# A change to a kernel

A Trainium2 kernel in raw Bass. Each change is traced through the code before it is run; then its result is given, and at the end why.

## The inputs

The reference program's inputs, by name, type and shape:

~~~text
x: float32 [32, 64, 128]
ctx_1024: float32 [32, 1601, 128]
L0_xattn_qkv_w: float32 [384, 128]
L0_xattn_qkv_b: float32 [384]
L0_xattn_sa_out_w: float32 [128, 128]
L0_xattn_sa_out_b: float32 [128]
L0_xattn_in_proj_w: float32 [384, 128]
L0_xattn_in_proj_b: float32 [384]
L0_xattn_mha_out_w: float32 [128, 128]
L0_xattn_mha_out_b: float32 [128]
L0_xattn_lin1_w: float32 [512, 128]
L0_xattn_lin1_b: float32 [512]
L0_xattn_lin2_w: float32 [128, 512]
L0_xattn_lin2_b: float32 [128]
L0_xattn_ln1_g: float32 [128]
L0_xattn_ln1_b: float32 [128]
L0_xattn_ln2_g: float32 [128]
L0_xattn_ln2_b: float32 [128]
L0_xattn_ln3_g: float32 [128]
L0_xattn_ln3_b: float32 [128]
L0_attn_wq: float32 [128, 128]
L0_attn_w_down: float32 [128, 64]
L0_attn_wk_up: float32 [64, 128]
L0_attn_wv_up: float32 [64, 128]
L0_attn_wo: float32 [128, 128]
L0_ffn_gate_weight: float32 [32, 128]
L0_ffn_e_score_correction_bias: float32 [32]
L0_ffn_experts_gate_up: float32 [32, 128, 128]
L0_ffn_experts_down: float32 [32, 128, 64]
L0_ffn_shared_gate_w: float32 [128, 128]
L0_ffn_shared_up_w: float32 [128, 128]
L0_ffn_shared_down_w: float32 [128, 128]
L1_xattn_W_Q: float32 [128, 128]
L1_xattn_b_Q: float32 [128]
L1_xattn_W_K: float32 [128, 128]
L1_xattn_b_K: float32 [128]
L1_xattn_W_V: float32 [128, 128]
L1_xattn_b_V: float32 [128]
L1_xattn_W_O: float32 [128, 128]
L1_xattn_b_O: float32 [128]
L1_attn_Wq: float32 [128, 128]
L1_attn_bq: float32 [128]
L1_attn_Wk: float32 [128, 128]
L1_attn_bk: float32 [128]
L1_attn_Wv: float32 [128, 128]
L1_attn_bv: float32 [128]
L1_attn_Wo: float32 [128, 128]
L1_attn_bo: float32 [128]
L1_attn_Ws1: float32 [128, 64]
L1_attn_bs1: float32 [64]
L1_attn_Ws2: float32 [64, 1]
L1_attn_bs2: float32 [1]
L1_ffn_W_in: float32 [2040, 128]
L1_ffn_b_in: float32 [2040]
L1_ffn_W_out: float32 [128, 2040]
~~~

## The kernel

This version passes the check below. Parts that the changes do not touch are left out, as marked.

~~~python
from contextlib import ExitStack
import numpy as np
import concourse.bass as bass
from concourse import mybir
ALU = mybir.AluOpType
ACT = mybir.ActivationFunctionType
AX = mybir.AxisListType
F32 = mybir.dt.float32
BF16 = mybir.dt.bfloat16
B, S, D, NK = 32, 64, 128, 1601
N = B * S
CH = 512
NC = N // CH
# ... lines 14 to 18 left out
TREES, NODES, INNER, LEAVES = 8, 255, 127, 128
FF = 512
SEL_K = 16
RAW = 96
ROWS = 98
HALF = 50
PAD = 9
TILE = 128
KTILES = [(t * TILE, min(TILE, NK - t * TILE)) for t in range(-(-NK // TILE))]
BIG = 3e38
SLOTS = 4
# ... lines 30 to 37 stand in the diff
        self.d = D // heads
        self.hg = heads // 4
        self.W = heads * S
# ... lines 41 to 45 left out
        col = 0
# ... lines 47 to 56 left out
        self.rows = self.pair * (self.d + 1)
        self.tiles = KTILES if cross else [(0, S)]
        per_exp = 1024 // self.W
# ... lines 60 to 79 stand in the diff
    def number_jobs(self):
        self.job_at, self.filled, self.freed, self.owner = {}, {}, {}, []
        count = {"act": 0, "dve": 0}
# ... lines 83 to 91 left out
        for b, kind, n in ((0, "K", 4), (0, "V", 4), (1, "K", 4), (0, "M", len(self.mjobs)), (0, "R", 1)):
            for j in range(n):
                number(b, kind, j)
        for b in range(B):
            for kind, j in self.order:
                if kind in AHEAD:
# ... lines 98 to 106 stand in the diff
    def emptied_before(self, job):
        need = {}
        for at in self.job_at[job]:
            if at >= self.work_banks:
# ... lines 111 to 114 left out
XA0 = Attention("xa0", 8, True)
SA0 = Attention("sa0", 16, False, masked=True, values_k=64)
XA1 = Attention("xa1", 16, True)
# ... lines 118 to 131 left out
W_COLS = _o
# ... lines 133 to 143 left out
def kernel_body(nc, xT, ctxT, wpack, bpack, experts, picks, trees, outT):
    ROUTED = nc.dram_tensor("routed", (E, N), F32, kind="Internal").ap()
    ctx = ExitStack()
    with ctx:
        def sb(name, shape, dt):
            return ctx.enter_context(nc.sbuf_tensor(name, shape, dt))
        sems = {}
        def sem(name):
            if name not in sems:
                sems[name] = ctx.enter_context(nc.semaphore(name))
            return sems[name]
        ps = ctx.enter_context(nc.psum_tensor("ps", [128, 8, 512], F32))
        W = sb("W", [128, W_COLS], F32)
        WB = sb("WB", [128, B_COLS], BF16)
        X = sb("X", [128, N], F32)
        T = sb("T", [128, N], F32)
        ABO = sb("ABO", [128, 8192], F32)
        A = ABO[:, 0:N]
        Bt = ABO[:, N:2 * N]
        C = sb("C", [128, N], F32)
        QS = sb("QS", [128, 4, N], BF16)
# ... lines 165 to 170 stand in the diff
        QW = sb("QW", [128, 8, 8 * S], BF16)
        HM = sb("HM", [128, 2], BF16)
        Pb = sb("Pb", [128, 4, 1024], F32)
        VS = sb("VS", [128, 2, 8 * 3 * PAD], F32)
        OE = sb("OE", [128, 2, 4 * S], F32)
        BV = sb("BV", [128, 4], F32)
        MX = sb("MX", [128, 2, 32], F32)
        MG = sb("MG", [128, 2, 8], F32)
        MH = sb("MH", [128, 2, 16, 2], BF16)
# ... lines 180 to 185 left out
        def w(name, a=0, b=None, rows=128):
            o, n = W_AT[name]
            return W[0:rows, o + a:o + (n if b is None else b)]
        def wb(name, rows=128):
            o, n = B_AT[name]
            return WB[0:rows, o:o + n]
        def bias(name, rows=128):
# ... lines 193 to 210 left out
        def layernorm(role, eng, call, src, dst, ready, gain=None, shift=None, banks_ready=None):
# ... lines 212 to 279 left out
            if role == "dve":
# ... lines 281 to 286 left out
                dve_reciprocal(2)
                dve_scale(0)
                dve_reciprocal(3)
# ... lines 290 to 304 stand in the diff
            if role == "sp" or role == "act" and by_act:
                eng.wait_ge(done[0], done[1] + NC - 1)
                for g in by_act if role == "act" else [g for g in range(4) if g not in by_act]:
                    for h in range(2):
                        row, c0 = 64 * h, 32 * g + 16 * h
                        if kind == "q":
                            pair = parts[c0:c0 + 16, 0:1, :].broadcast_to([16, 2, N])
                        else:
                            pair = parts[c0:c0 + 16, :, :]
                        eng.dma_start(stacked[row:row + 32, g, :], pair).then_inc(stacked_s, 16)
                        eng.dma_start(stacked[row + 34:row + 50, g, :], parts[c0:c0 + 16, order[2], :]).then_inc(stacked_s, 16)
            return stacked_s, (call + 1) * 16 * 16
        def project_split(role, eng, call, weights, bname, ready, parts, bank=lo_bank):
            pe_s, hi_s, lo_s = sem("proj_sum"), sem("proj_hi"), sem("proj_lo")
            n = call * NC
            for c in range(NC):
# ... lines 321 to 323 left out
                if role == "act":
                    eng.wait_ge(pe_s, n + c + 1)
                    nc.scalar.activation(ck(parts[:, 0, :], c), bank(c), ACT.Identity,
                                         bias=bias(bname)).then_inc(hi_s, 1)
                if role == "dve":
                    eng.wait_ge(hi_s, n + c + 1)
# ... lines 330 to 335 stand in the diff
        def cross_attention(role, eng, att, part, bname, inputs_ready=None, banks_ready=None):
# ... lines 337 to 343 stand in the diff
            scores, exps, pv, oev, own = (sem(f"cross_{k}") for k in ("scores", "exps", "pv", "oev", "own"))
# ... lines 345 to 364 stand in the diff
            def banks_free(job):
                for by, count in att.emptied_before(job).items():
                    eng.wait_ge(freed[by], XA0.total[by] * past + count)
# ... lines 368 to 371 left out
            def unit(b, x):
                return b * NE + x
            def score_banks(b, x):
                first, last = sorted((2 * unit(b, x) + i) % att.score_banks for i in range(2))
                return ps[:, first:last + 1:last - first, :]
            def buffer(b, x):
                return unit(b, x) % 4
            def pe_keys(b, j):
# ... lines 380 to 445 stand in the diff
                    eng.wait_ge(*emptied((b, "V", 3), "act"))
                    if b:
                        eng.wait_ge(oev, items + b)
                    else:
                        eng.wait_ge(vones, 2 * past + 2)
                eng.wait_ge(exps, units + unit(b, x) + 1)
                for ti, tile in enumerate(att.exps[x]):
                    _, n = att.tiles[tile]
                    for r, quad, h0, nh, v0, oc in att.groups:
# ... lines 455 to 461 stand in the diff
            def pe_value_bias():
                for r, quad, h0, nh, v0, oc in att.groups:
                    m = nh * (att.d + 1)
                    mm = nc.tensor.matmul(ps[32 * quad:32 * quad + m, SUM, r:r + 1], w(f"{t}_vb", v0, v0 + m),
                                          w("mean", 0, 1), start=True, stop=True, skip_group_check=True,
                                          tile_position=(0, 32 * quad))
                mm.then_inc(bv_rows, 1)
            def pe_value_bias_out():
                eng.wait_ge(bv_cols, past + 1)
                for r in range(2):
                    mm = nc.tensor.matmul(ps[:, SUM, 8:9], w(f"{t}_o", r * D, (r + 1) * D), BV[:, r:r + 1],
                                          start=(r == 0), stop=(r == 1))
# ... lines 474 to 490 stand in the diff
            def act_values(b, j):
                job = (b, "V", j)
                if j == 0 and b >= 2:
                    eng.wait_ge(pv, units + (b - 1) * NE)
# ... lines 495 to 497 left out
                nc.scalar.activation(
                    V[0:n, b % 2, ts[0]:ts[0] + len(ts), 0:att.NV].rearrange("p t (h e) -> p t h e", h=att.H)[:, :, :, 0:att.d],
                    work(job)[0:n, 0:len(ts) * D].rearrange("p (t h e) -> p t h e", t=len(ts), h=att.H),
                    ACT.Copy).then_inc(freed["act"], 1)
            def act_output(b):
                eng.wait_ge(pv, units + (b + 1) * NE)
                if att.pair == 1:
                    nc.scalar.activation(Oall[:, b, :], ps[:, SUM, 0:att.NO], ACT.Copy).then_inc(oev, 1)
                else:
                    if b >= 2:
                        eng.wait_ge(own, 3 * (b - 1))
                    nc.scalar.activation(OE[:, b % 2, :], ps[:, SUM, 0:2 * att.NO], ACT.Copy).then_inc(oev, 1)
            def pool_own(b):
# ... lines 511 to 515 left out
                eng.wait_ge(oev, items + b + 1)
                nc.gpsimd.tensor_tensor(out, both[:, :, 0, :], mine[0], ALU.mult).then_inc(own, 1)
# ... lines 518 to 528 stand in the diff
                eng.wait_ge(*emptied(job, "act"))
                nc.vector.scalar_tensor_tensor(keys(b)[:, 1, c0:c0 + n], work(job)[:, 0:n], bias(f"bk{t[-1]}"),
                                               keys(b)[:, 0, c0:c0 + n], ALU.add, ALU.subtract).then_inc(freed["dve"], 1)
            def dve_maxima(b, j):
                job = (b, "M", j)
                g, c0, n = att.mjobs[j]
                eng.wait_ge(*filled_with(job))
                if j == 0 and b >= 2:
                    eng.wait_ge(negm, items + b - 1)
                first, last = att.banks(job)[0], att.banks(job)[-1]
# ... lines 539 to 556 stand in the diff
                nc.vector.scalar_tensor_tensor(MH[:, b % 2, 0:att.units, 0], top, -2.0, top, ALU.mult, ALU.add).then_inc(mx, 1)
                eng.wait_ge(mx, 2 * items + 2 * b + 2)
                nc.vector.scalar_tensor_tensor(MH[:, b % 2, 0:att.units, 1], top, -1.0, MH[:, b % 2, 0:att.units, 0],
                                               ALU.mult, ALU.subtract).then_inc(negm, 1)
# ... lines 561 to 578 stand in the diff
                else:
                    eng.wait_ge(*filled_with((b - 3, "V", len(att.vjobs) - 1)))
                eng.dma_start(context(b), ctxT[b]).then_inc(s_ctx[b % 3], 16)
            def sp_stack(b):
# ... lines 583 to 599 stand in the diff
                        pe_keys(0, j)
                    if role == "act":
                        act_keys(0, j)
                    if role == "dve":
                        dve_keys_low(0, j)
                if role == "sp":
# ... lines 606 to 612 stand in the diff
                    pe_values(0, j)
                pe_value_bias_out()
# ... lines 615 to 656 left out
            if role == "dve":
                eng.wait_ge(*banks_ready)
                nc.vector.memset(ps[:, SUM, :], 0.0).then_inc(ready, 1)
                eng.wait_ge(bv_rows, past + 1)
                nc.vector.tensor_copy(BV[:, 0:2], ps[:, SUM, 0:2]).then_inc(bv_cols, 1)
                eng.wait_ge(bv_out, past + 1)
                nc.vector.tensor_tensor(BV[:, 2:3], ps[:, SUM, 8:9], bias(bname), ALU.add)
                for j in range(4):
                    dve_keys_low(1, j)
# ... lines 666 to 697 stand in the diff
                if att.pair == 2:
                    pool_own(B - 1)
            if role == "sp":
# ... lines 701 to 709 left out
        def self_attention(role, eng, att, q_stacked, k_stacked, src, banks_ready):
            pairs, kk, rows = B // 2, att.values_k, HALF + 1
            past = 1 if att is SA1 else 0
            Oall = ABO[:, 0:B * att.NO].rearrange("p (b o) -> p b o", b=B)
            filled, mx, negm, qbuilt = (sem(f"self_{k}") for k in ("filled", "mx", "negm", "qbuilt"))
            scores, exps, pv, oev, ready = (sem(f"self_{k}") for k in ("scores", "exps", "pv", "oev", "ready"))
            freed = {"act": sem("self_freed_act"), "dve": sem("self_freed_dve")}
            before = pairs * past
            mask_rows = (sem("mask_rows"), 16 * (4 + 16 * past))
            half = [slice(64 * h, 64 * h + rows) for h in range(2)]
# ... lines 720 to 733 left out
            def work(job):
                return ps[:, 4 + (filled_at[job] - 1) % 4, :]
# ... lines 736 to 744 left out
            def queries(p, u):
                return QW[:, p % 4 * 2 + u, :]
# ... lines 747 to 750 left out
                nc.tensor.matmul(work(("V", p, 0))[:, 0:att.NV], src[0:kk, 2 * p * S:(2 * p + 2) * S],
                                 w(f"{att.name}_v", rows=kk), start=True, stop=True).then_inc(filled, 1)
            def pe_maxima(p):
# ... lines 754 to 756 left out
                for u in range(2):
                    for g in range(4):
                        for h in range(2):
                            mm = nc.tensor.matmul(work(("M", p, h))[:, (u * 4 + g) * S:(u * 4 + g + 1) * S],
                                                  queries(p, u)[half[h], g * 128:(g + 1) * 128],
                                                  KSA[half[h], g, tokens(p, u)], start=True, stop=True,
                                                  tile_position=(64 * h, 0))
                mm.then_inc(filled, 2)
            def pe_shift_rows(p):
                eng.wait_ge(negm, before + p + 1)
                for u in range(2):
                    bank_free(("R", p, u))
                    for g in range(4):
                        for h in range(2):
                            row = 32 + 64 * h
                            mm = nc.tensor.matmul(work(("R", p, u))[row:row + 2, g * 128:(g + 1) * 128],
                                                  MH[:, p % 2, h * 8 + u * 4 + g, :], wb("ident16"),
                                                  start=True, stop=True, tile_position=(0, row))
# ... lines 775 to 789 left out
            def pe_product(p):
# ... lines 791 to 796 left out
                for r, i, quad, head, v0, oc in att.products():
                    for u in range(2):
                        mm = nc.tensor.matmul(
# ... lines 800 to 803 left out
                            tile_position=(64 * u, 32 * quad))
# ... lines 805 to 836 left out
            def dve_shift(p):
# ... lines 838 to 841 left out
                top = MX[:, p % 2, 0:16]
# ... lines 843 to 846 left out
            def dve_shift_rows(p):
                eng.wait_ge(*filled_with(("R", p, 1)))
                nc.vector.tensor_copy(queries(p, 1)[96:98, :], work(("R", p, 1))[96:98, :]).then_inc(freed["dve"], 1)
            def pool_queries(p):
                if p >= 4:
                    eng.wait_ge(scores, before + p - 3)
                for u in range(2):
                    if before + p + u:
                        eng.wait_ge(qbuilt, 2 * before + 2 * p + u)
                    nc.gpsimd.tensor_tensor(
                        queries(p, u)[0:64 + rows, :].rearrange("p (g h q) -> p g h q", g=4, h=2),
                        QS[0:64 + rows, :, tokens(p, u)].unsqueeze(2).broadcast_to([64 + rows, 4, 2, S]),
                        HM[0:64 + rows, :].unsqueeze(1).unsqueeze(3).broadcast_to([64 + rows, 4, 2, S]), ALU.mult
                        ).then_inc(qbuilt, 1)
            if role == "pe":
# ... lines 862 to 868 stand in the diff
                pe_maxima(1)
                pe_shift_rows(0)
# ... lines 871 to 919 left out
        def attention_out(role, eng, att, call, wname, den, bname, dst, residual):
# ... lines 921 to 937 left out
            def part(c):
# ... lines 939 to 1230 left out
            def unit(sweep, item, cc):
                return (item + sweep * NI) * 2 + cc
# ... lines 1233 to 1560 left out
        def program(role, eng):
            first_w, stream, rest_w = sem("loaded_first"), sem("loaded_stream"), sem("loaded_rest")
            if role == "sp":
                eng.dma_start(W[:, 0:W_EARLY], wpack[:, 0:W_EARLY]).then_inc(first_w, 16)
                load_context(role, eng, XA0, 0)
                eng.dma_start(X[:, :], xT).then_inc(stream, 16)
                eng.dma_start(W[:, W_EARLY:], wpack[:, W_EARLY:]).then_inc(rest_w, 16)
                eng.dma_start(WB[:, :], bpack).then_inc(rest_w, 16)
                load_context(role, eng, XA0, 1)
            if role == "dve":
                nc.vector.memset(epst[:, :], EPS).then_inc(sem("eps_set"), 1)
                nc.vector.memset(HM[:, :], 0.0).then_inc(sem("half_zero"), 1)
# ... lines 1573 to 1580 stand in the diff
            keys_out = cross_attention(role, eng, XA0, "first", "bo0")
            if role == "pe":
                eng.wait_ge(stream, 16)
            s = layernorm(role, eng, 0, X, T, None, banks_ready=keys_out)
# ... lines 1585 to 1592 stand in the diff
            s = dense_ff(role, eng, s)
            s = layernorm(role, eng, 3, A, T, s, gain="g3", shift="b3")
            s = add_to_stream(role, eng, s)
            if role == "sp":
                eng.wait_ge(sem("cross_scores"), B * XA0.NE)
                for stacked, line in ((KSA, "krow"), (QS, "qrow")):
                    for row in (HALF, 64 + HALF):
                        eng.dma_start(stacked[row:row + 1, :, :].rearrange("a g (b q) -> a (g b) q", b=B),
                                      wb(line, rows=1).unsqueeze(1).broadcast_to([1, 4 * B, S])).then_inc(sem("mask_rows"), 16)
                eng.wait_ge(sem("half_zero"), 1)
                (hm2, _), (hm4, _) = B_AT["hm2"], B_AT["hm4"]
                for row in (0, 64):
# ... lines 1605 to 1614 stand in the diff
                for c in range(NC):
                    eng.wait_ge(s[0], s[1] + c)
                    nc.tensor.matmul(lo_bank(c)[0:64, :], w("down"), ck(T, c), start=True, stop=True).then_inc(lat_pe, 1)
            if role == "act":
                for c in range(NC):
# ... lines 1620 to 1626 stand in the diff
            s = attention_out(role, eng, SA0, 1, "sa0_o", "den16", None, X, X)
            s = layernorm(role, eng, 5, X, T, s)
            s = moe_stage(role, eng, s)
            if role == "pe":
                eng.wait_ge(s[0], NC)
            if role == "sp":
# ... lines 1633 to 1648 stand in the diff
            mask_dmas(role, eng, "act", [(1, HALF), (1, 64 + HALF), (0, 64 + HALF)])
            k_stacked = split_halves(role, eng, 1, k_lo, KSA, "k", (0, 1))
            self_attention(role, eng, SA1, q_stacked, k_stacked, T, (k_lo[0], k_lo[1] + NC - 1))
            s = attention_out(role, eng, SA1, 3, "sa1_o", "den16", "s_bo", X, X)
# ... lines 1653 to 1678 left out
    for r, quad, h0, nh, v0, oc in att.groups:
# ... lines 1680 to 1688 left out
    for r, quad, h0, nh, v0, oc in att.groups:
# ... lines 1690 to 1696 left out
    for r, quad, h0, nh, v0, oc in att.groups:
# ... lines 1698 to 1723 left out
    wp = np.zeros((128, W_COLS), z)
# ... lines 1725 to 1779 left out
    for r, quad, h0, nh, v0, oc in SA0.groups:
# ... lines 1781 to 1839 left out
    rows = np.arange(RAW) % 32
    for hg, dd in ((2, 16), (4, 8)):
        heads = (rows[:, None] // dd == np.arange(hg)[None, :]).astype(z)
# ... lines 1843 to 1852 left out
        args.append(nc.dram_tensor(name, a.shape, mybir.dt.from_np(a.dtype), kind="ExternalInput").ap())
# ... lines 1854 to 1857 left out
~~~

## The check

Each version is built for the chip and then run in the instruction-level simulator with its race detector on. The run must end, and the outputs must be finite and agree with the reference within bounds. A version can fail by a data race, a semaphore race, a deadlock, NaN or inf, wrong values, a read of memory that it has not written, or a refusal by the build. The simulator fills memory that was never written with NaN and refuses most reads of bytes that still belong to an earlier tile. The race detector takes semaphore waits and drains, with what follows from them, as order. Queue order serves between TensorE's matmuls and transposes, except in the row-tile case below; on another engine it does not order a compute instruction's write after an earlier compute instruction's read, whatever the distance. It also counts as data races, when nothing orders them, two engines on one PSUM bank and 32-partition quadrant, reads included; two matmuls from different row tiles of one tiling mode into one bank and quadrant; and two Pool instructions in which different Q7 cores both read or both write the same 16 partitions, the cores being counted from each operand's start partition. A wait on an engine's compute instruction covers its earlier compute instructions. Most reads of SBUF or PSUM bytes last written under another tensor's name are refused, padding included.

## Change 1, to the kernel above

~~~diff
--- before.py
+++ after.py
@@ -30,8 +30,7 @@
 ORDERS = {
     16: ("M0 K0 K1 H0 H1 P-1 S0 M1 K2 K3 S1 H2 H3 V0 M2 S2 V1 M3 S3 M4 P0 M5 S4 P1 M6 S5 M7 P2 M8 S6 M9 P3 P4 S7 "
          "M10 P5 M11 S8 M12 P6 P7 M13 S9 V2 M14 S10 M15 P8 P9 S11 V3 P10 R0 P11 S12 "),
-    8: ("P-1 M0 M1 K0 K1 K2 H0 K3 V0 H1 H2 H3 M2 S0 M3 V1 M4 S1 M5 S2 M6 M7 M8 P0 P1 M9 S3 M10 M11 S4 M12 V2 M13 "
-         "S5 M14 S6 V3 M15 P2 P3 P4 R0 P5 ")}
+    8: ("M0 M1 S0 P-1 K0 H0 K1 K2 K3 S1 H1 H2 H3 V0 V1 M2 S2 P0 M3 P1 M4 S3 V2 M5 S4 M6 P2 M7 S5 V3 P3 P4 P5 R0 S6 ")}
 class Attention:
     def __init__(self, name, heads, cross, masked=False, values_k=D):
         self.name, self.H, self.cross, self.masked, self.values_k = name, heads, cross, masked, values_k
@@ -60,20 +59,22 @@
         self.exps = [list(range(i, min(i + per_exp, len(self.tiles)))) for i in range(0, len(self.tiles), per_exp)]
         self.NE = len(self.exps)
         self.units = heads // 2
-        self.halved = heads == 16
+        self.single = cross and heads == 8
         q4 = 402
         self.kchunks = [(c * q4, min(q4, NK - c * q4)) for c in range(4)] if cross else []
         self.vjobs = [list(range(i, min(i + 4, len(self.tiles)))) for i in range(0, len(self.tiles), 4)]
-        self.mjobs = [(u, c0, n) for u in range(4) for c0, n in self.kchunks]
+        self.mjobs = [(u, c0, n) for u in range(2 if self.single else 4) for c0, n in self.kchunks]
         self.scale = 1.0 / float(np.sqrt(self.d))
         if cross:
-            self.score_banks, self.sum_bank, self.work_banks = (3, 3, 4) if self.halved else (4, 4, 3)
-            self.stacks = 16 if self.halved else 12
+            self.score_banks, self.sum_bank, self.work_banks = 3, 3, 4
+            self.stacks = 8
             self.order = [(t[0], int(t[1:])) for t in ORDERS[heads].split()]
             self.number_jobs()
             self.late = sum(1 for kind, j in self.order if kind == "P" and j < 0)
     def columns(self, head):
-        return (head // 2 % 2 * 8 + head // 4 * 2 + head % 2) * S if self.halved else head * S
+        return (head // 2 % 2 * 8 + head // 4 * 2 + head % 2) * S
+    def probabilities(self, head, ti):
+        return head % 2 * 512 + ti * 256 + head // 2 * S if self.single else self.columns(head)
     def products(self):
         return [(r, i, quad, h0 + i, v0 + i * (self.d + 1) + h0 // 2 * PAD, r * S)
                 for r in range(2) for i in range(self.pair) for gr, quad, h0, nh, v0, oc in self.groups if gr == r]
@@ -98,9 +99,9 @@
                     number(b + AHEAD[kind], kind, j)
         self.total = dict(count)
     def banks_of(self, job):
-        return 2 if job[1] == "M" and self.halved else 1
+        return 2 if job[1] == "M" else 1
     def emptied_by(self, job):
-        return {"K": ["act", "dve"], "V": ["act"], "M": ["dve"], "R": ["act", "dve"] if self.halved else ["act"]}[job[1]]
+        return {"K": ["act", "dve"], "V": ["act"], "M": ["dve"], "R": ["act", "dve"]}[job[1]]
     def banks(self, job):
         first = 8 - self.work_banks
         return sorted(first + at % self.work_banks for at in self.job_at[job])
@@ -165,6 +166,8 @@
         HL = sb("HL", [128, 2, N], BF16)
         HLQ = ABO[:, 2 * N:3 * N].bitcast(BF16).rearrange("p (a n) -> p a n", a=2)
         CT = sb("CT", [128, 2, NK], F32)
+        CL = sb("CL", [128, NK], BF16)
+        WS = sb("WS", [128, 2, 2, D], BF16)
         KST = sb("KST", [128, 3, 4, NK], BF16)
         KSA = KST[:, :, :, :].rearrange("p a g k -> p (a g k)")[:, 0:4 * N].rearrange("p (g n) -> p g n", g=4)
         V = sb("V", [128, 2, len(KTILES), 144], F32)
@@ -290,15 +293,6 @@
                 for c in range(1, NC):
                     dve_scale(c)
             return out_s, n + 1
-        def split_rows(role, eng, call, done, stacked, kind, by_act):
-            stacked_s = sem(f"stacked_{kind}")
-            if role in ("sp", "act"):
-                eng.wait_ge(done[0], done[1] + NC - 1)
-                for g in by_act if role == "act" else [g for g in range(4) if g not in by_act]:
-                    for p, part in enumerate((0, 0, 1)):
-                        eng.dma_start(stacked[32 * p:32 * p + 32, g, :],
-                                      HLQ[32 * g:32 * g + 32, part, :]).then_inc(stacked_s, 16)
-            return stacked_s, (call + 1) * 12 * 16
         def split_halves(role, eng, call, done, stacked, kind, by_act=()):
             stacked_s = sem(f"halves_{kind}")
             parts, order = (HLQ, (0, 0, 1)) if kind == "q" else (HL, (0, 1, 0))
@@ -330,6 +324,18 @@
                     nc.vector.scalar_tensor_tensor(ck(parts[:, 1, :], c), bank(c), bias(bname), ck(parts[:, 0, :], c),
                                                    ALU.add, ALU.subtract).then_inc(lo_s, 1)
             return lo_s, n + 1
+        def split_weights(role, eng, att, call):
+            hi_s, lo_s = sem("weights_hi"), sem("weights_lo")
+            if role == "pool":
+                eng.wait_ge(sem("ones_set"), 4)
+            values = w(f"{att.name}_v").rearrange("p (h e) -> p h e", e=att.d + 1)[:, :, 0:att.d]
+            for k, full in enumerate((w(f"{att.name}_k").rearrange("p (h e) -> p h e", e=att.d), values)):
+                hi, lo = [WS[:, k, part, :].rearrange("p (h e) -> p h e", e=att.d) for part in range(2)]
+                if role == "act":
+                    nc.scalar.activation(hi, full, ACT.Copy).then_inc(hi_s, 1)
+                if role == "pool":
+                    eng.wait_ge(hi_s, 2 * call + k + 1)
+                    nc.gpsimd.tensor_tensor(lo, full, hi, ALU.subtract).then_inc(lo_s, 1)
         def load_context(role, eng, att, item):
             if role == "sp":
                 eng.dma_start(CT[:, item, :], ctxT[item]).then_inc(sem(f"cross_ctx{item}"), 16)
@@ -337,7 +343,7 @@
             t, NE = att.name, att.NE
             Oall = (ABO[:, N:N + B * att.NO] if att.H == 8 else ABO[:, 0:B * att.NO]).rearrange("p (b o) -> p b o", b=B)
             s_ctx = [sem(f"cross_ctx{i}") for i in range(3)]
-            s_kst = [sem(f"{t}_kst{i}") for i in range(3)]
+            s_kst = [[sem(f"{t}_kst{i}_groups{p}") for p in range(2)] for i in range(3)]
             freed = {"act": sem("cross_freed_act"), "dve": sem("cross_freed_dve")}
             filled = sem(f"{t}_filled")
             mx, negm, qbuilt = (sem(f"cross_{k}") for k in ("mx", "negm", "qbuilt"))
@@ -345,20 +351,27 @@
             ready, vones, bv_rows, bv_cols, bv_out = (sem(f"cross_{k}") for k in ("ready", "vones", "bvr", "bvc", "bvo"))
             past = 1 if att is XA1 else 0
             items = B * past
+            shifts = slice(32, 34), slice(96, 98)
             units = B * XA0.NE * past
             spare = T if past else A
             SUM = att.sum_bank
             half = [slice(64 * h, 64 * h + HALF) for h in range(2)]
-            def heads(x):
-                return x.rearrange("p (h e) -> p h e", e=att.d + 1)[:, :, 0:att.d]
             def keys(b):
                 return C[:, :].bitcast(BF16).rearrange("p (a n) -> p a n", a=2) if b % 2 else HL
             def context(b):
                 return CT[:, b % 3, :] if b % 3 < 2 else spare[:, 0:NK]
+            def context_hi(b):
+                return context(b).bitcast(BF16).rearrange("p (n t) -> p n t", t=2)[:, :, 1]
+            def context_lo(b):
+                if b % 3 == 2:
+                    return CL[:, :]
+                return ABO[:, 3 * N:4 * N].bitcast(BF16)[:, b % 3 * N:b % 3 * N + NK]
+            def lowered(b):
+                return sem("cross_low"), items + b + 1
             def context_in(b):
                 return s_ctx[b % 3], 16 * (len(range(b % 3, B, 3)) * past + b // 3 + 1)
-            def kst_landed(b):
-                return s_kst[b % 3], (b // 3 + 1) * att.stacks * 16
+            def kst_landed(b, p):
+                return s_kst[b % 3][p], (b // 3 + 1) * att.stacks * 16
             def work(job):
                 banks = att.banks(job)
                 return ps[:, banks[0], :] if len(banks) == 1 else ps[:, banks[0]:banks[1] + 1:banks[1] - banks[0], :]
@@ -380,66 +393,78 @@
                 job = (b, "K", j)
                 c0, n = att.kchunks[j]
                 if j == 0:
-                    eng.wait_ge(*context_in(b))
+                    eng.wait_ge(*(lowered(b) if b else context_in(b)))
                 banks_free(job)
-                nc.tensor.matmul(work(job)[:, 0:n], w(f"{t}_k"), context(b)[:, c0:c0 + n],
-                                 start=True, stop=True).then_inc(filled, 1)
+                if b:
+                    for i, (wp, moving) in enumerate(((0, context_hi(b)), (1, context_hi(b)), (0, context_lo(b)))):
+                        mm = nc.tensor.matmul(work(job)[:, 0:n], WS[:, 0, wp, :], moving[:, c0:c0 + n],
+                                              start=(i == 0), stop=(i == 2))
+                else:
+                    mm = nc.tensor.matmul(work(job)[:, 0:n], w(f"{t}_k"), context(b)[:, c0:c0 + n], start=True, stop=True)
+                mm.then_inc(filled, 1)
             def pe_values(b, j):
                 job = (b, "V", j)
+                if b == 0 and j == 0:
+                    eng.wait_ge(sem("weights_lo"), 2 * past + 2)
+                    eng.wait_ge(*lowered(0))
                 banks_free(job)
                 for i, tile in enumerate(att.vjobs[j]):
                     k0, n = att.tiles[tile]
-                    mm = nc.tensor.matmul(heads_out(work(job)[0:n, i * D:(i + 1) * D]), context(b)[:, k0:k0 + n],
-                                          heads(w(f"{t}_v")), start=True, stop=True)
+                    for k, (still, wp) in enumerate(((context_hi(b), 0), (context_hi(b), 1), (context_lo(b), 0))):
+                        mm = nc.tensor.matmul(work(job)[0:n, i * D:(i + 1) * D], still[:, k0:k0 + n],
+                                              WS[:, 1, wp, :], start=(k == 0), stop=(k == 2))
                 mm.then_inc(filled, 1)
-            def heads_out(x):
-                return x.rearrange("p (h e) -> p h e", e=att.d)
+            def queries(b, h, g):
+                return QS[half[h], g, b * S:(b + 1) * S]
             def pe_maxima(b, j):
                 job = (b, "M", j)
-                g, c0, n = att.mjobs[j]
-                if j == 0:
-                    eng.wait_ge(qbuilt, items + b + 1)
-                    eng.wait_ge(*kst_landed(b))
+                u, c0, n = att.mjobs[j]
+                if j == 0 and not att.single:
+                    eng.wait_ge(qbuilt, b + 1)
+                if j in (0, len(att.mjobs) // 2):
+                    eng.wait_ge(*kst_landed(b, 2 * j // len(att.mjobs)))
                 banks_free(job)
-                if att.halved:
-                    for h in range(2):
-                        mm = nc.tensor.matmul(work(job)[:, h, 0:n], QW[half[h], b % 3, g * 128:(g + 1) * 128],
-                                              KST[half[h], b % 3, g, c0:c0 + n], start=True, stop=True,
+                for h in range(2):
+                    if att.single:
+                        for i in range(2):
+                            g = 2 * u + i
+                            mm = nc.tensor.matmul(work(job)[64 * i:64 * i + 64, h, 0:n], queries(b, h, g),
+                                                  KST[half[h], b % 3, g, c0:c0 + n], start=True, stop=True,
+                                                  skip_group_check=True, tile_position=(64 * h, 64 * i))
+                    else:
+                        mm = nc.tensor.matmul(work(job)[:, h, 0:n], QW[half[h], b % 3, u * 128:(u + 1) * 128],
+                                              KST[half[h], b % 3, u, c0:c0 + n], start=True, stop=True,
                                               tile_position=(64 * h, 0))
-                else:
-                    mm = nc.tensor.matmul(work(job)[:, 0:n], QW[0:RAW, b % 3, g * 128:(g + 1) * 128],
-                                          KST[0:RAW, b % 3, g, c0:c0 + n], start=True, stop=True)
                 mm.then_inc(filled, 1)
             def pe_shift_rows(b, j):
                 job = (b, "R", j)
                 if j == 0:
                     eng.wait_ge(negm, items + b + 1)
                 banks_free(job)
-                for g in range(4):
-                    for h in range(2) if att.halved else (None,):
-                        unit_at, row = (g, 96) if h is None else (2 * g + h, 32 + 64 * h)
-                        mm = nc.tensor.matmul(work(job)[row:row + 2, g * 128:(g + 1) * 128], MH[:, b % 2, unit_at, :],
+                for u in range(att.units // 2):
+                    for h in range(2):
+                        row = 32 + 64 * h
+                        mm = nc.tensor.matmul(work(job)[row:row + 2, u * 128:(u + 1) * 128], MH[:, b % 2, 2 * u + h, :],
                                               wb("ident16"), start=True, stop=True, tile_position=(0, row))
                 mm.then_inc(filled, 1)
             def pe_scores(b, x):
                 if x == 0:
                     for by in att.freed[(b, "R", 0)]:
                         eng.wait_ge(*emptied((b, "R", 0), by))
-                emptied_exp = unit(b, x) - (1 if att.score_banks == 3 else 2)
+                emptied_exp = unit(b, x) - 1
                 if emptied_exp >= 0:
                     eng.wait_ge(exps, units + emptied_exp + 1)
                 out = score_banks(b, x)
                 for ti, tile in enumerate(att.exps[x]):
                     k0, n = att.tiles[tile]
                     for g in range(4):
-                        if att.halved:
-                            for h in range(2):
-                                mm = nc.tensor.matmul(out[0:n, h, g * 128:(g + 1) * 128], KST[half[h], b % 3, g, k0:k0 + n],
-                                                      QW[half[h], b % 3, g * 128:(g + 1) * 128], start=True, stop=True,
-                                                      tile_position=(64 * h, 0))
-                        else:
-                            mm = nc.tensor.matmul(out[0:n, ti, g * 128:(g + 1) * 128], KST[0:ROWS, b % 3, g, k0:k0 + n],
-                                                  QW[0:ROWS, b % 3, g * 128:(g + 1) * 128], start=True, stop=True)
+                        for h in range(2):
+                            if att.single:
+                                col, wide, moving = ti * 256 + g * S, S, queries(b, h, g)
+                            else:
+                                col, wide, moving = g * 128, 128, QW[half[h], b % 3, g * 128:(g + 1) * 128]
+                            mm = nc.tensor.matmul(out[0:n, h, col:col + wide], KST[half[h], b % 3, g, k0:k0 + n], moving,
+                                                  start=True, stop=True, tile_position=(64 * h, 0))
                 mm.then_inc(scores, 1)
             def pe_product(b, x):
                 if x == 0:
@@ -455,7 +480,7 @@
                         m = nh * (att.d + 1)
                         mm = nc.tensor.matmul(
                             ps[32 * quad:32 * quad + m, SUM, oc:oc + nh * S], V[0:n, b % 2, tile, v0:v0 + m],
-                            Pb[0:n, buffer(b, x), ti * att.W + att.columns(h0):ti * att.W + att.columns(h0) + nh * S],
+                            Pb[0:n, buffer(b, x), att.probabilities(h0, ti):att.probabilities(h0, ti) + nh * S],
                             start=(tile == 0 and r == 0), stop=(tile == len(att.tiles) - 1),
                             skip_group_check=True, tile_position=(0, 32 * quad))
                 mm.then_inc(pv, 1)
@@ -474,17 +499,18 @@
                 mm.then_inc(bv_out, 1)
             def act_exp(b, x):
                 n = att.tiles[att.exps[x][0]][1]
-                banks = len(att.exps[x]) * att.W // 512
+                wide = len(att.exps[x]) * att.W // 2
                 if unit(b, x) >= 4:
                     eng.wait_ge(pv, units + unit(b, x) - 3)
                 eng.wait_ge(scores, units + unit(b, x) + 1)
-                nc.scalar.activation(Pb[0:n, buffer(b, x), 0:banks * 512].rearrange("p (a c) -> p a c", a=banks),
-                                     score_banks(b, x)[0:n, 0:banks, :], ACT.Exp, scale=att.scale).then_inc(exps, 1)
+                nc.scalar.activation(Pb[0:n, buffer(b, x), :].rearrange("p (a c) -> p a c", a=2)[:, :, 0:wide],
+                                     score_banks(b, x)[0:n, :, 0:wide], ACT.Exp, scale=att.scale).then_inc(exps, 1)
             def act_keys(b, j):
                 job = (b, "K", j)
                 c0, n = att.kchunks[j]
                 if j == 0 and b >= 2:
-                    eng.wait_ge(*kst_landed(b - 2))
+                    for p in range(2):
+                        eng.wait_ge(*kst_landed(b - 2, p))
                 eng.wait_ge(*filled_with(job))
                 nc.scalar.activation(keys(b)[:, 0, c0:c0 + n], work(job)[:, 0:n], ACT.Identity, bias=bias(f"bk{t[-1]}")
                                      ).then_inc(freed["act"], 1)
@@ -518,11 +544,17 @@
                 nc.gpsimd.tensor_tensor(both[:, :, 1, :], both[:, :, 1, :], mine[1], ALU.mult).then_inc(own, 1)
                 eng.wait_ge(own, 3 * b + 2)
                 nc.gpsimd.tensor_tensor(out, out, both[:, :, 1, :], ALU.add).then_inc(own, 1)
+            def shift_rows(b, h):
+                if att.single:
+                    return QS[shifts[h], :, b * S:(b + 1) * S]
+                return QW[shifts[h], b % 3, :]
+            def found_rows(job, h):
+                rows = work(job)[shifts[h], 0:att.W // 2]
+                return rows.rearrange("p (g q) -> p g q", g=4) if att.single else rows
             def act_shift_rows(b):
                 job = (b, "R", 0)
                 eng.wait_ge(*filled_with(job))
-                row = 32 if att.halved else 96
-                nc.scalar.activation(QW[row:row + 2, b % 3, :], work(job)[row:row + 2, :], ACT.Copy).then_inc(freed["act"], 1)
+                nc.scalar.activation(shift_rows(b, 0), found_rows(job, 0), ACT.Copy).then_inc(freed["act"], 1)
             def dve_keys_low(b, j):
                 job = (b, "K", j)
                 c0, n = att.kchunks[j]
@@ -539,18 +571,14 @@
                 if last - first > 1:
                     nc.vector.reduce_max(MX[:, b % 2, 2 * j:2 * j + 1], ps[:, first, 0:n], AX.X)
                     nc.vector.reduce_max(MX[:, b % 2, 2 * j + 1:2 * j + 2], ps[:, last, 0:n], AX.X).then_inc(freed["dve"], 1)
-                elif att.halved:
+                else:
                     nc.vector.reduce_max(MX[:, b % 2, 2 * j:2 * j + 2], work(job)[:, :, 0:n], AX.X).then_inc(freed["dve"], 1)
-                else:
-                    nc.vector.reduce_max(MX[:, b % 2, j:j + 1], work(job)[:, 0:n], AX.X).then_inc(freed["dve"], 1)
             def dve_shift(b):
                 eng.wait_ge(*emptied((b, "M", len(att.mjobs) - 1), "dve"))
                 top = MG[:, b % 2, 0:att.units]
-                if att.halved:
-                    nc.vector.reduce_max(top.rearrange("p (g h) -> p g h", h=2),
-                                         MX[:, b % 2, :].rearrange("p (g c h) -> p g h c", g=4, h=2), AX.X).then_inc(mx, 1)
-                else:
-                    nc.vector.reduce_max(top, MX[:, b % 2, 0:16].rearrange("p (g c) -> p g c", g=4), AX.X).then_inc(mx, 1)
+                nc.vector.reduce_max(top.rearrange("p (g h) -> p g h", h=2),
+                                     MX[:, b % 2, 0:2 * len(att.mjobs)].rearrange("p (g c h) -> p g h c", c=4, h=2), AX.X
+                                     ).then_inc(mx, 1)
                 eng.wait_ge(mx, 2 * items + 2 * b + 1)
                 if b >= 2:
                     eng.wait_ge(*filled_with((b - 2, "R", 0)))
@@ -561,18 +589,21 @@
             def dve_shift_rows(b):
                 job = (b, "R", 0)
                 eng.wait_ge(*filled_with(job))
-                nc.vector.tensor_copy(QW[96:98, b % 3, :], work(job)[96:98, :]).then_inc(freed["dve"], 1)
+                nc.vector.tensor_copy(shift_rows(b, 1), found_rows(job, 1)).then_inc(freed["dve"], 1)
             def pool_queries(b):
                 if b >= 3:
                     eng.wait_ge(scores, units + (b - 2) * NE)
                 if b:
-                    eng.wait_ge(qbuilt, items + b)
-                rows = 64 + HALF if att.halved else RAW
-                mask = HM[0:rows, :] if att.halved else wb("hm2", rows=rows)
+                    eng.wait_ge(qbuilt, b)
+                rows = 64 + HALF
                 nc.gpsimd.tensor_tensor(
                     QW[0:rows, b % 3, :].rearrange("p (g h q) -> p g h q", g=4, h=2),
                     QS[0:rows, :, b * S:(b + 1) * S].unsqueeze(2).broadcast_to([rows, 4, 2, S]),
-                    mask.unsqueeze(1).unsqueeze(3).broadcast_to([rows, 4, 2, S]), ALU.mult).then_inc(qbuilt, 1)
+                    HM[0:rows, :].unsqueeze(1).unsqueeze(3).broadcast_to([rows, 4, 2, S]), ALU.mult).then_inc(qbuilt, 1)
+            def pool_context_low(b):
+                eng.wait_ge(*context_in(b))
+                nc.gpsimd.tensor_tensor(context_lo(b), context(b), context_hi(b), ALU.subtract
+                                        ).then_inc(sem("cross_low"), 1)
             def sp_context(b):
                 if b == 2:
                     eng.wait_ge(sem("proj_sum"), NC * (past + 1))
@@ -583,17 +614,12 @@
                 eng.wait_ge(*emptied((b, "K", 3), "dve"))
                 if b >= 3:
                     eng.wait_ge(scores, units + (b - 2) * NE)
-                if att.halved:
-                    for g in range(4):
-                        for h in range(2):
-                            a, c0 = 64 * h, 32 * g + 16 * h
-                            eng.dma_start(KST[a:a + 32, b % 3, g, :], keys(b)[c0:c0 + 16, :, 0:NK]).then_inc(s_kst[b % 3], 16)
-                            eng.dma_start(KST[a + 34:a + 50, b % 3, g, :], keys(b)[c0:c0 + 16, 0, 0:NK]).then_inc(s_kst[b % 3], 16)
-                else:
-                    for p, term in enumerate((0, 1, 0)):
-                        for g in range(4):
-                            eng.dma_start(KST[32 * p:32 * p + 32, b % 3, g, :], keys(b)[32 * g:32 * g + 32, term, 0:NK]
-                                          ).then_inc(s_kst[b % 3], 16)
+                for g in range(4):
+                    landed = s_kst[b % 3][g // 2]
+                    for h in range(2):
+                        a, c0 = 64 * h, 32 * g + 16 * h
+                        eng.dma_start(KST[a:a + 32, b % 3, g, :], keys(b)[c0:c0 + 16, :, 0:NK]).then_inc(landed, 16)
+                        eng.dma_start(KST[a + 34:a + 50, b % 3, g, :], keys(b)[c0:c0 + 16, 0, 0:NK]).then_inc(landed, 16)
             if part == "first":
                 for j in range(4):
                     if role == "pe":
@@ -606,7 +632,9 @@
                     sp_stack(0)
                 return emptied((0, "K", 3), "dve")
             if role == "pe":
-                eng.wait_ge(sem("ones_set"), 2 + past)
+                eng.wait_ge(sem("ones_set"), 4)
+                if att.single:
+                    eng.wait_ge(*inputs_ready)
                 eng.wait_ge(ready, past + 1)
                 pe_value_bias()
                 for j in range(4):
@@ -666,32 +694,36 @@
                 for j in range(len(att.mjobs)):
                     dve_maxima(0, j)
                 dve_shift(0)
-                if att.halved:
-                    dve_shift_rows(0)
+                dve_shift_rows(0)
                 for b in range(B):
                     for kind, j in att.order:
                         if kind == "M" and b + 1 < B:
                             dve_maxima(b + 1, j)
                             if j == len(att.mjobs) - 1:
                                 dve_shift(b + 1)
-                        if kind == "R" and att.halved and b + 1 < B:
+                        if kind == "R" and b + 1 < B:
                             dve_shift_rows(b + 1)
                         if kind == "H" and b + 2 < B:
                             dve_keys_low(b + 2, j)
             if role == "pool":
-                eng.wait_ge(sem("ones_set"), 2 + past)
                 for u in range(2):
                     if u:
                         eng.wait_ge(vones, 2 * past + 1)
                     nc.gpsimd.memset(V[:, u, :, 0:att.NV].rearrange("p t (h e) -> p t h e", h=att.H)[:, :, :, att.d],
                                      1.0).then_inc(vones, 1)
+                pool_context_low(0)
+                pool_context_low(1)
                 eng.wait_ge(vones, 2 * past + 2)
-                eng.wait_ge(*inputs_ready)
-                pool_queries(0)
-                pool_queries(1)
+                if not att.single:
+                    eng.wait_ge(*inputs_ready)
+                    pool_queries(0)
+                    pool_queries(1)
+                pool_context_low(2)
                 for b in range(B):
+                    if b + 3 < B:
+                        pool_context_low(b + 3)
                     for kind, j in att.order:
-                        if kind == "M" and j == 0 and b + 2 < B:
+                        if kind == "M" and j == 0 and b + 2 < B and not att.single:
                             pool_queries(b + 2)
                         if kind == "P" and j == -1 and b and att.pair == 2:
                             pool_own(b - 1)
@@ -862,7 +894,6 @@
                 eng.wait_ge(sem("value_pads"), 1)
                 eng.wait_ge(*banks_ready)
                 pe_values(0)
-                eng.wait_ge(sem("ones_set"), 3)
                 eng.wait_ge(*k_stacked)
                 eng.wait_ge(*mask_rows)
                 pe_maxima(0)
@@ -1573,8 +1604,9 @@
                 nc.vector.memset(VS[:, :, :].rearrange("p u (g i e) -> p (u g) i e", g=8, i=3)[:, :, 1, :], 0.0
                                  ).then_inc(sem("value_pads"), 1)
             if role == "pool":
-                nc.gpsimd.memset(KST[96:98, :, :, :].rearrange("p a g k -> p (a g k)"), 1.0).then_inc(sem("ones_set"), 1)
-                nc.gpsimd.memset(QS[96:98, :, :].rearrange("p g n -> p (g n)"), 0.0).then_inc(sem("ones_set"), 1)
+                for rows in (slice(32, 34), slice(96, 98)):
+                    nc.gpsimd.memset(KST[rows, :, :, :].rearrange("p a g k -> p (a g k)"), 1.0).then_inc(sem("ones_set"), 1)
+                    nc.gpsimd.memset(QS[rows, :, :].rearrange("p g n -> p (g n)"), 0.0).then_inc(sem("ones_set"), 1)
             if role == "act":
                 eng.wait_ge(sem("eps_set"), 1)
             eng.wait_ge(first_w, 16)
@@ -1585,8 +1617,9 @@
             s = diagonal_attention(role, eng, s)
             s = layernorm(role, eng, 1, A, T, s, gain="g1", shift="b1")
             eng.wait_ge(rest_w, 32)
+            split_weights(role, eng, XA0, 0)
             q_lo = project_split(role, eng, 0, w("c_wq"), "bq0", s, HLQ)
-            s = split_rows(role, eng, 0, q_lo, QS, "q", (2, 3))
+            s = split_halves(role, eng, 0, q_lo, QS, "q", (2, 3))
             cross_attention(role, eng, XA0, "rest", "bo0", s, (q_lo[0], q_lo[1] + NC - 1))
             s = attention_out(role, eng, XA0, 0, "xa0_o", "xa0_den", "bo0", A, T)
             s = layernorm(role, eng, 2, A, T, s, gain="g2", shift="b2")
@@ -1605,10 +1638,6 @@
                     eng.dma_start(HM[row:row + 32, :], bpack[0:32, hm2:hm2 + 2]).then_inc(sem("half_mask"), 16)
                     eng.dma_start(HM[row + 34:row + 50, :], bpack[0:16, hm4:hm4 + 2]).then_inc(sem("half_mask"), 16)
                     eng.dma_start(HM[row + HALF:row + HALF + 1, :], bpack[RAW:RAW + 1, hm4:hm4 + 2]).then_inc(sem("half_mask"), 16)
-            if role == "pool":
-                eng.wait_ge(sem("cross_scores"), B * XA0.NE)
-                nc.gpsimd.memset(KST[32:34, :, :, :].rearrange("p a g k -> p (a g k)"), 1.0).then_inc(sem("ones_set"), 1)
-                eng.wait_ge(sem("ones_set"), 3)
             s = layernorm(role, eng, 4, X, T, s)
             lat_pe, lat = sem("lat_pe"), sem("lat_out")
             if role == "pe":
@@ -1620,7 +1649,7 @@
                     eng.wait_ge(lat_pe, c + 1)
                     nc.scalar.activation(C[0:64, c * CH:(c + 1) * CH], lo_bank(c)[0:64, :], ACT.Copy).then_inc(lat, 1)
             q_lo = rotary(role, eng, 0, "sa0_q", D, T, (lat, 1), HLQ, A)
-            q_stacked = split_halves(role, eng, 0, q_lo, QS, "q")
+            q_stacked = split_halves(role, eng, 1, q_lo, QS, "q")
             k_lo = rotary(role, eng, 1, "sa0_k", 64, C, (lat, 1), HL, ABO[:, 3 * N:4 * N])
             k_stacked = split_halves(role, eng, 0, k_lo, KSA, "k", (2, 3))
             self_attention(role, eng, SA0, q_stacked, k_stacked, C, (k_lo[0], k_lo[1] + NC - 1))
@@ -1633,16 +1662,17 @@
                 eng.wait_ge(s[0], NC)
             load_context(role, eng, XA1, 0)
             load_context(role, eng, XA1, 1)
+            split_weights(role, eng, XA1, 1)
             keys_out = cross_attention(role, eng, XA1, "first", "bo1")
             s = layernorm(role, eng, 6, X, T, s, banks_ready=keys_out)
             q_lo = project_split(role, eng, 1, w("xa1_q"), "bq1", s, HLQ)
-            s = split_halves(role, eng, 1, q_lo, QS, "q", (2, 3))
+            s = split_halves(role, eng, 2, q_lo, QS, "q", (2, 3))
             cross_attention(role, eng, XA1, "rest", "bo1", s, (q_lo[0], q_lo[1] + NC - 1))
             s = attention_out(role, eng, XA1, 2, "xa1_o", "den16", "bo1", X, X)
             s = layernorm(role, eng, 7, X, T, s)
             s = choice_stage(role, eng, s)
             q_lo = project_split(role, eng, 2, w("sa1_q"), "s_bq", s, HLQ)
-            q_stacked = split_halves(role, eng, 2, q_lo, QS, "q")
+            q_stacked = split_halves(role, eng, 3, q_lo, QS, "q")
             if role == "pe":
                 eng.wait_ge(sem("ch_imp"), NC)
             k_lo = project_split(role, eng, 3, w("sa1_k"), "s_bk", (sem("ln_out"), 7 * NC + 1), HL, hi_bank)
~~~

### Trace

1. Hunks in order.
- ORDERS[8]: new job order for XA0.
- `Attention`: `single`, 3 score banks, 4 work banks, 8 stacks, `probabilities`; `banks_of` and `emptied_by` made uniform.
- New tensors CL and WS.
- `split_rows` removed; `split_weights` added (sems weights_hi, weights_lo).
- `s_kst` split by group pair; `context_hi`, `context_lo`, `cross_low` added.
- PE keys, values, maxima, shift rows and scores rewritten.
- Exp layout changed; shift rows go into QS for XA0.
- `dve_maxima` and `dve_shift` unified.
- Pool: `pool_queries` for XA1 only, `pool_context_low` added.
- `sp_stack` uses the halves layout.
- ones_set memsets of rows 32:34 and 96:98 all placed at the start; the later KST memset and its waits removed.
- XA0's Q goes through `split_halves`; call numbers shift by one.

2. XA0 layout. The stack puts `32 * g + 16 * h` at half h, group g, so head = 2g + h. Scores go to bank h, column ti*256 + g*64. `probabilities(head, ti)` is head%2*512 + ti*256 + head//2*64. Head 5, tile 1 gives 512+256+128 = 896 in both. Exp covers 512 columns per bank for two tiles and 256 for the thirteenth tile alone. The layout agrees.

3. Banks. Do two row tiles meet in one bank? Scores and maxima use `out[.., h, ..]` with row tile 64h, so h picks the bank. Shift rows use quadrants 1 and 3 with row 0. Units rotate over 3 score banks: unit 1 takes banks 2 and 0, unit 0 took 0 and 1, and `emptied_exp = unit(b, x) - 1` makes PE wait for exp 0. No collision.

4. Maxima and shift. `units` is 4 and there are 8 maxima jobs, two columns each, so MX columns 0:16. Job u=1, chunk 3 is j=7, columns 14 and 15, folded as (g c h). PE transposes MH into columns u*128 + i*64 + q, which is group 2u+i. `found_rows` reads 256 columns and `shift_rows` writes QS[32:34] and QS[96:98] in item b's columns. Maxima of item b read those rows earlier; R's `filled` follows them on PE, so the write is ordered. Rows 32:34 and 96:98 start at zero, and PE waits ones_set 4.

5. Weights. Act writes WS hi, increments weights_hi; Pool waits 1 then 2, writes lo. PE's `pe_values(0, 0)` waits weights_lo 2, and 4 for XA1, before any WS read if it precedes `pe_keys(1, j)`, as `number_jobs` has V of item 0 before K of item 1. The wait reaches Act's writes through Pool. The Pool memsets starting at partition 32 use other cores than a 128-partition write, but `eng.wait_ge(sem("ones_set"), 4)` stands between.

6. Context low parts. Items 0 and 1 lie in ABO 3N:4N as bf16, columns 0..1600 and 2048..3648; item 2 lies in CL. Oall for XA0 begins at N and HLQ is 2N:3N. Item 3 reuses item 0's slot: `pool_context_low(3)` waits `context_in(3)`, whose DMA waits for V 3 of item 0 filled, the last reader. For XA1 the first load follows `eng.wait_ge(s[0], NC)` on sp. Closed.

7. Order string. M0..M7, K0..K3, H0..H3, V0..V3, S0..S6, P-1, P0..P5 and R0 each occur once; P-1 is the previous item's seventh product. Exp of S6 needs P2, which precedes it. Pool waits for context b+3 need V of item b, filled one iteration earlier. No cycle is visible; sp's exact loop is left out.

8. Semaphores. XA0 no longer increments cross_qbuilt, and XA1 waits b+1 without `items`. Halves calls for q are 0, 1, 2, 3, each 16 DMAs of 16, so targets are 256, 512, 768, 1024. Each `s_kst` pair counts 8 DMAs per item, matching `stacks = 8`. These agree.

9. Removed writer. `split_rows` wrote `stacked[32 * p:32 * p + 32, g, :]` for p = 0, 1, 2: QS partitions 0..95. Who writes QS partitions 51..63 now? `split_halves` writes 0..31, 34..49, 64..95 and 98..113. The memsets write 32, 33, 96 and 97. The qrow DMAs write `(HALF, 64 + HALF)`, 50 and 114. Shift rows touch 32, 33, 96 and 97. That leaves 51..63 with no printed writer.

10. Who reads them? SA0's `pool_queries` reads `QS[0:64 + rows, :, tokens(p, u)]` with `rows = HALF + 1` = 51, that is partitions 0..114, including 51..63. XA1's reads 0..113. For XA0, PE reads `half[h]` only, 0..49 and 64..113, so XA0 itself is clean. The first bad read is SA0, p = 0, u = 0.

11. Could the zero mask close it? HM is memset to 0.0 on all 128 partitions, but the multiply still reads QS, and NaN times 0 is NaN. PE never reads QW rows 51..63, so output values would not show it; the read itself remains. The HM memset covers HM only.

12. Could left-out code fill QS? Diagonal attention runs before XA0, and XA0 needs QS rows 32:34 and 96:98 still zero from the start, so a full-height use there would break maxima. For dense_ff, sp writes QS row 50 after waiting only `cross_scores`; a full-height use of QS there would collide with that DMA unless a hidden wait stood inside. Neither place looks like a writer of 51..63. The full tensor declaration gives no initial value.

13. KST rows 51..63 also lose their writer, but maxima and scores of SA0 take KSA through `half[h]`, 0..50 and 64..114. These never touch them.

14. Forecast. Banks, counts and order close as far as printed. The certain fault on every schedule is the Pool read of QS partitions 51..63 in SA0, never written once `split_rows` is gone. It would be met as a read of unwritten memory.

Verdict before the run: it reads memory that it has not written, or goes out of bounds (chance of passing: 10 in 100).

### Result

The version read memory that it had not written, or went out of bounds.

~~~text
RuntimeError: Attempt to read data for sbuf tensor QS (id: 12) accessed memory that's partially uninitialized
~~~

## Trying a fix

Steps 9 to 11 found this: QS, partly uninitialized, lacks partitions 51..63, which Pool reads. Widening the first QS memset to 32:64 supplies them for both readers. Because it now crosses rows 34..49, the stacking queues must wait for `ones_set` 4.

~~~diff
--- before.py
+++ after.py
@@ -1605,7 +1605,7 @@
                                  ).then_inc(sem("value_pads"), 1)
             if role == "pool":
-                for rows in (slice(32, 34), slice(96, 98)):
+                for rows, zeros in ((slice(32, 34), slice(32, 64)), (slice(96, 98), slice(96, 98))):
                     nc.gpsimd.memset(KST[rows, :, :, :].rearrange("p a g k -> p (a g k)"), 1.0).then_inc(sem("ones_set"), 1)
-                    nc.gpsimd.memset(QS[rows, :, :].rearrange("p g n -> p (g n)"), 0.0).then_inc(sem("ones_set"), 1)
+                    nc.gpsimd.memset(QS[zeros, :, :].rearrange("p g n -> p (g n)"), 0.0).then_inc(sem("ones_set"), 1)
             if role == "act":
                 eng.wait_ge(sem("eps_set"), 1)
@@ -1620,4 +1620,6 @@
             split_weights(role, eng, XA0, 0)
             q_lo = project_split(role, eng, 0, w("c_wq"), "bq0", s, HLQ)
+            if role in ("sp", "act"):
+                eng.wait_ge(sem("ones_set"), 4)
             s = split_halves(role, eng, 0, q_lo, QS, "q", (2, 3))
             cross_attention(role, eng, XA0, "rest", "bo0", s, (q_lo[0], q_lo[1] + NC - 1))
~~~

Partitions 51..63 become finite zeros, and nothing printed overwrites them. The memset count stays 4, with no new space, and the waits order the zeros before the stacking and `qrow` DMAs. The waits need only Pool's opening work, so they close no cycle. The risks are a left-out early use of QS rows 34..63, a Pool core overlap in partitions 48..63, or a fault in SA0 or later that the stop hid. Chance of passing: 77 in 100.

The patched version passed the check.

The run confirms that zeroing QS partitions 51..63 ends the refusal and that the check finds no further fault behind it; the patched version was not run on a chip. It cures the fault by defining the bytes, and gives up nothing of the change. The two guards on `ones_set` went in together with the memset, so their need is not proven: left-out lines may already order Pool before the stacking. No other printed place needs mending.

## Why change 1 failed

The deciding rule is the checker's refusal of unwritten bytes, stated by the check. Before the change `split_rows` protected the same Pool reads. The printed code indicates only the checker objects: Pool puts the product in QW rows 51..63, and TensorE takes QW through `half[h]`. Stale bits on a chip, even NaN, would reach none of the printed matmuls; the score matmuls of self-attention are left out.

The trace in hindsight. Steps 9 and 10 decided it: the removed writer of QS 0..95, then the Pool operand of 115 partitions. Step 11 rightly kept the zero mask from excusing the read. Step 12 rested on an inference about left-out lines of diagonal attention and `dense_ff`; the failure agrees that nothing there fills all of QS. Step 7 left sp's loop unseen; the patched version keeps the change's order string and ran to the end, so that order holds.

To carry over. When a writer that covered a full partition range is replaced by one that leaves gaps, list the written partitions and compare them with every later operand of that tensor, including full-height reads in stages the change does not touch and rows that a zero mask makes irrelevant.
